# A change to a kernel

A Trainium2 kernel in raw Bass. Each change is traced through the code before it is run; then its result is given, and at the end why.

## The inputs

From the reference program:

~~~python
kernel_name = 'mk_seq_postln_d2_jaxref_r4_7f6b8a'
~~~

The reference program's inputs, by name, type and shape:

~~~text
L0_attn_x: float32 [2, 1024, 512]
L0_attn_wq: float32 [512, 512]
L0_attn_wk: float32 [512, 512]
L0_attn_wv: float32 [512, 512]
L0_attn_wo: float32 [512, 512]
L0_attn_lambda_q1: float32 [16]
L0_attn_lambda_k1: float32 [16]
L0_attn_lambda_q2: float32 [16]
L0_attn_lambda_k2: float32 [16]
L0_attn_subln_w: float32 [32]
L0_ffn_gate_w: int32 [2048, 512]
L0_ffn_gate_scale: float32 [2048]
L0_ffn_up_w: int32 [2048, 512]
L0_ffn_up_scale: float32 [2048]
L0_ffn_down_w: int32 [512, 2048]
L0_ffn_down_scale: float32 [512]
L1_attn_Wq: float32 [512, 512]
L1_attn_Wk: float32 [128, 512]
L1_attn_Wv: float32 [128, 512]
L1_attn_Wo: float32 [512, 512]
L1_attn_lambda_q1: float32 [16]
L1_attn_lambda_k1: float32 [16]
L1_attn_lambda_q2: float32 [16]
L1_attn_lambda_k2: float32 [16]
L1_attn_ln_w: float32 [32]
L1_ffn_weight: float32 [512, 512]
L1_ffn_scale_weight: float32 [512]
L1_ffn_bias: float32 [512]
~~~

## The kernel

This version passes the check below. Parts that the changes do not touch are left out, as marked.

~~~python
import math
from contextlib import ExitStack
import concourse.bass as bass
from concourse import mybir
F32 = mybir.dt.float32
BF16 = mybir.dt.bfloat16
I32 = mybir.dt.int32
F32R = mybir.dt.float32r
ALU = mybir.AluOpType
ACT = mybir.ActivationFunctionType
AX = mybir.AxisListType
ds = bass.ds
P = 128
B, T, D = 2, 1024, 512
TOK = B * T
KD = D // P
CH = 512
NCH = TOK // CH
NT = TOK // P
HD = 16
VD = 2 * HD
NH = D // VD
KV_HEADS = 4
PARTS = 2
FFN = 2048
FT = FFN // P
Q_PART = [0, 0, 1]
K_PART = [0, 1, 0]
SROWS = len(Q_PART) * HD
FROWS = SROWS + 2
HALF = P // 2
STACK_LOADS = 2 * (len(Q_PART) + len(K_PART))
KT = T // P
QC = T // CH
QPC = CH // P
HEADS = B * NH
# ... lines 37 to 42 left out
LAST_LAG = 6
# ... lines 44 to 53 left out
PAIR_RING = 4
# ... lines 55 to 59 left out
PART_BUFFERS = 3
EARLY_UNITS = 4
LOAD_SLOTS = 6
class Layer:
    def __init__(self, name, k_dims, v_dims, causal, pattern, first_pairs, copied_after):
# ... lines 65 to 67 left out
        self.units = NCH * (self.q_tiles + self.k_tiles)
# ... lines 69 to 71 left out
        self.joint = not causal
        self.ring = RING - 1 if self.joint else RING
        self.prob_ring = JOINT_PRING if self.joint else PRING
        if self.joint:
            self.steps = [(qc, kt, 0) for kt in range(KT) for qc in range(QC)]
        else:
            self.steps = [(qc, kt, max(0, kt - QPC * qc) * P)
                          for qc in range(QC) for kt in range(QPC * (qc + 1))]
        self.rounds = KT if self.joint else len(self.steps)
        self.outputs = 3 if self.joint else QC
        self.pairs = []
        for qt in range(KT):
            keys = (qt + 1) * P if causal else T
            for kc in range(-(-keys // CH)):
                self.pairs.append((qt, kc, min(CH, keys - kc * CH), causal and kc == qt // QPC))
        self.masking = [u for u, x in enumerate(self.pairs) if x[3]]
# ... lines 88 to 95 stand in the diff
            if item[0] == "pair":
                self.bank_at["maxima", *item[1:], 0], self.bank_at["maxima", *item[1:], 1] = bank, bank + 1
                fills += 1
                self.filled_at["maxima", *item[1:], 0] = self.filled_at["maxima", *item[1:], 1] = fills
                bank += 2
            elif item[0] in ("maxima", "shift", "turn"):
                fills += 1
                self.bank_at[item], self.filled_at[item] = bank, fills
                bank += 1
        self.user = [x for x, _ in sorted(self.bank_at.items(), key=lambda x: x[1])]
        reduced = 0
        for item in self.user:
            if item[0] == "turn" and self.joint:
                self.freed_at[item] = 2 * (item[1] + 1)
            else:
                reduced += 1
                self.freed_at[item] = reduced
    def projections(self):
        MT = self.q_tiles + self.k_tiles
# ... lines 115 to 138 stand in the diff
            at = done[name][sub]
            done[name][sub] += 1
            if at < HEADS * size:
                out.append((name, *divmod(at, size), sub))
        for _ in range(HEADS):
            for what in self.pattern:
                if what in "SUV":
                    for _ in range(2 if what == "S" else 1):
                        take("score", S, 0 if done["score"][0] == done["score"][1] else 1)
                elif what in "PQR":
                    for sub in {"P": (0, 1), "Q": (0,), "R": (1,)}[what]:
                        take("maxima", U, sub)
                elif what == "X" and done["shift"] < HEADS:
                    out.append(("shift", done["shift"]))
                    done["shift"] += 1
                elif what == "D" and first_skipped:
                    first_skipped -= 1
                elif what == "D":
                    out.append(("ones", *divmod(done["ones"], ONES_ROUNDS)))
                    done["ones"] += 1
                    if done["ones"] % ONES_ROUNDS == 0:
                        turns.append(done["ones"] // ONES_ROUNDS - 1)
                elif what == "T" and turns and self.joint:
                    n = turns.pop(0)
                    out += [("turn", n, 0), ("turn", n, 1)]
                elif what == "T" and turns:
                    out.append(("turn", *turns.pop(0)))
                elif what == "W":
                    n, s = divmod(done["sum"], self.rounds)
                    out.append(("sum", n, s))
                    done["sum"] += 1
                    if not self.joint and s in self.qc_last:
                        turns.append((n, self.qc_last.index(s)))
        if self.joint:
            out += [("ones", *divmod(i, ONES_ROUNDS)) for i in range(done["ones"], HEADS * ONES_ROUNDS)]
            return out + [("turn", HEADS - 1, 0), ("turn", HEADS - 1, 1)]
        return out + [("turn", *t) for t in turns]
    def masked_before(self, n, u):
        at = self.masking.index(u)
        return (n, self.masking[at - 1]) if at else (n - 1, self.masking[-1])
    def v_column(self, n):
        tile = (n // NH) * KT
        col = (n % NH) * VD if self.v_dims == D else ((n % NH) // (NH // KV_HEADS)) * VD
        return tile, col
# ... lines 183 to 189 stand in the diff
    def __init__(self, ctx, nc, name, size):
        self.nc, self.name = nc, name
        self.offset = -(-nc.sbuf_base // SBUF_ALIGN) * SBUF_ALIGN
        self.whole = ctx.enter_context(nc.sbuf_tensor(name, [P, size], F32))
    def taken_by(self, user, shape, dtype, at=0):
        return self.nc.alloc_sbuf_tensor_at(f"{self.name}_{user}", shape, dtype, offset=self.offset + 4 * at)
class Split:
    def __init__(self, hi, lo):
# ... lines 198 to 205 left out
def wait_from_first(engine, semaphore, count):
    if not isinstance(count, int) or count > 0:
        engine.wait_ge(semaphore, count)
def attention_phase(nc, L, xT, q_parts_d, k_parts_d, v_sb, attn_area, w_first, neg_lambda, C, early_q, early_k, mean_sq, wo, norm_w,
                    loads, w_d=None, x_stage=None, xT_d=None, more_prob=()):
    S, U, KH, MT = len(L.steps), len(L.pairs), L.k_heads, L.q_tiles + L.k_tiles
    PAIRS = HEADS // 2
    widths = [D, L.k_dims, L.v_dims]
    first_load = xT_d is not None
    attn = attn_area.whole
    with ExitStack() as ctx:
        sb = lambda n, s, d: ctx.enter_context(nc.sbuf_tensor(f"{L.name}_{n}", s, d))
        ps = lambda n, s, d: ctx.enter_context(nc.psum_tensor(f"{L.name}_{n}", s, d))
        sem = lambda n: ctx.enter_context(nc.semaphore(f"{L.name}_{n}"))
        w_at = [KD * sum(widths[:i]) for i in range(3)]
        staged = [attn_area.whole[:, w_first + at:w_first + at + KD * x].rearrange("p (k n) -> p k n", k=KD)
                  for at, x in zip(w_at, widths)]
        w_area = Area(ctx, nc, f"{L.name}_w_hi", max(KD * sum(widths), PRING * 2 * CH + 2 * CH + 4 * QPC * VD + KT * VD))
# ... lines 224 to 226 left out
        part_room = [sb(f"part{r}", [P, PARTS, CH], F32R) for r in range(PART_BUFFERS)]
        part = [[room[:, i, :] for i in range(PARTS)] for room in part_room]
        q = [early_q] + [xT.hi[:, 2 * (i % 2):2 * (i % 2) + 2, (i // 2) * T:(i // 2 + 1) * T] for i in range(PAIR_RING)]
        k = [early_k] + [xT.lo[:, 2 * (i % 2):2 * (i % 2) + KH, (i // 2) * T:(i // 2 + 1) * T] for i in range(PAIR_RING)]
        prob = [w_area.taken_by(f"prob{i}", [P, 2, CH], F32, i * 2 * CH) for i in range(PRING)]
        prob += more_prob
        half_size = (4 if L.joint else 2) * QPC * VD
        sums = w_area.taken_by("sums", [P, 2, CH], F32, PRING * 2 * CH)
        half = w_area.taken_by("half", [P, 4, QPC, VD] if L.joint else [P, QPC, 2, VD], F32, PRING * 2 * CH + 2 * CH)
        ones_rows = attn_area.taken_by(f"{L.name}_ones_rows", [2, T], F32R, NT * D - T)
        ones = sb("ones", [P, VD], F32)
        maxima = sb("maxima", [P, 2, 2 * KT, 2], F32)
        shift = sb("shift", [P, 2 * KT], F32)
        shift_rows = [sb(f"shift_rows{i}", [2 * KT, P], F32R) for i in range(2)]
        if L.causal:
            masked_scores = [sb(f"masked_scores{i}", [P, CH], BF16) for i in range(2)]
            mask, mask_made, masked = sb("mask", [P, CH], F32), sem("mask_made"), sem("masked")
# ... lines 244 to 248 left out
        pairs = [room[:, :, :].bitcast(F32) for room in part_room]
        w_in = x_in = 3 * [None]
        if first_load:
            w_in, x_in = [None, sem("w_in1"), sem("w_in2")], [None] + [sem(f"x_in{c}") for c in range(1, NCH)]
            pool_hi, pool_lo = sem("pool_hi"), sem("pool_lo")
        split_hi, split_lo = sem("split_hi"), sem("split_lo")
        qk_done, v_done, v_kept = sem("qk_done"), sem("v_done"), sem("v_kept")
        part_hi, part_lo = sem("part_hi"), sem("part_lo")
# ... lines 257 to 262 stand in the diff
        shift_made, shift_copied = sem("shift_made"), sem("shift_copied")
        out_recip, out_kept = sem("out_recip"), sem("out_kept")
        if L.joint:
            paired, ones_summed, ones_copied = sem("paired"), sem("ones_summed"), sem("ones_copied")
            turn_copied = sem("turn_copied")
        loaded, squared, averaged, wo_ready = sem("loaded"), sem("squared"), sem("averaged"), sem("wo_ready")
        squares = w_area.taken_by("squares", [P, KT, VD], F32, PRING * 2 * CH + 2 * CH + half_size)
        wo_stage, wo_split = wo
        block = ctx.enter_context(nc.Block())
        jobs = [(staged[0][:, i, :], w[0][:, i, :], None) for i in range(KD)]
        if first_load:
            jobs += [(x_stage[:, i, 0:CH], xT[:, i, 0:CH], None) for i in range(KD)]
        qk_jobs = len(jobs)
        jobs += [(staged[1][:, i, :], w[1][:, i, :], w_in[1]) for i in range(KD)]
        jobs += [(staged[2][:, i, :], w[2][:, i, :], w_in[2]) for i in range(KD)]
# ... lines 278 to 320 stand in the diff
                    for i in range(2):
                        row = HALF * sub + SROWS + i
                        sp.dma_start(q[slot(n // 2)][row:row + 1, n % 2, :].bitcast(F32),
                                     shift_rows[i][sub * KT:(sub + 1) * KT, :].bitcast(F32)).then_inc(shift_in, 16)
            def load_w(i):
                sp.dma_start(staged[i], w_d[i].rearrange("(k p) n -> p k n", p=P)).then_inc(w_in[i], 16)
            def load_x(c):
                cols = slice(c * CH, (c + 1) * CH)
                sp.dma_start(x_stage[:, :, cols], xT_d.rearrange("(k p) n -> p k n", p=P)[:, :, cols]
                             ).then_inc(x_in[c], 16)
            def store(u):
                c, m = L.tile[u]
                dst, mm, dims = (q_parts_d, m, D) if m < L.q_tiles else (k_parts_d, m - L.q_tiles, L.k_dims)
                first = (c // QC) * (dims // HD) + mm * (P // HD)
                sp.wait_ge(part_lo, u + 1)
# ... lines 336 to 344 stand in the diff
                for c in range(1, NCH):
                    load_x(c)
# ... lines 347 to 369 stand in the diff
            pool.memset(ones_rows[:, :].bitcast(F32), 1.0).then_inc(ready, 1)
            if L.causal:
                pool.memset(mask[:, :], 0.0).then_inc(mask_made, 1)
                pool.wait_ge(mask_made, 1)
                pool.affine_select(out=mask[:, CH - P:CH], in_=mask[:, CH - P:CH], compare_op=ALU.is_ge, fill=MASKED,
                                   base=0, pattern=[[-1, P]], channel_multiplier=1).then_inc(mask_made, 1)
            if first_load:
                for c in range(1, NCH):
                    pool.wait_ge(x_in[c], 16)
                    for i in range(KD):
                        at = (slice(None), i, slice(c * CH, (c + 1) * CH))
# ... lines 381 to 386 stand in the diff
                    pool.wait_ge(wo_ready, step)
                elif loads:
                    pool.wait_ge(loaded, 16 * len(loads))
                    pool.wait_ge(summed, HEADS // 2 * L.rounds)
                if what == 0:
                    op = pool.tensor_scalar(wo_stage[:, k, :], wo_stage[:, k, :], norm_w, 1.0 - LAMBDA_INIT, ALU.mult,
                                            ALU.mult)
                elif what == 1:
# ... lines 395 to 414 left out
            def add_pair(n, s):
                i = pair_index(n, s)
                room, step = i % PART_BUFFERS, n * S + s
                if i < PART_BUFFERS:
                    pool.wait_ge(stored[room], 16 * PARTS * len(range(room, L.units, PART_BUFFERS)))
                else:
                    m, p = divmod((i - PART_BUFFERS) // QC, PAIRED)
                    pool.wait_ge(ones_summed, m * ONES_ROUNDS + p + 1)
                pool.wait_ge(exped, 2 * (step + 1))
                pool.tensor_tensor(pairs[room], prob[(step - QC) % L.prob_ring][:, :, :], prob[step % L.prob_ring][:, :, :],
                                   ALU.add).then_inc(paired, 1)
            for n in range(HEADS):
                for s in range(S):
                    if L.joint and L.steps[s][1] % 2 and L.steps[s][1] < 2 * PAIRED:
                        add_pair(n, s)
                    for m in range(max(n - 1, 0), n + 1):
                        if L.joint and (2 * (m * S + S - 1) + 1 + L.copied_after[2]) // 2 == n * S + s:
                            finish(m)
                    if diagonal(s):
                        off = L.steps[s][2]
                        part = prob[(n * S + s) % L.prob_ring][:, :, off:off + P]
                        pool.wait_ge(exped, 2 * (n * S + s + 1))
                        pool.affine_select(out=part, in_=part, compare_op=ALU.is_ge, fill=0.0, base=0,
                                           pattern=[[0, 2], [1, P]], channel_multiplier=-1).then_inc(masked, 1)
                if loads and HEADS // 2 < n <= HEADS // 2 + 3 * KD:
                    prepare_wo(n - HEADS // 2 - 1)
# ... lines 441 to 444 left out
            if L.joint:
                finish(HEADS - 1)
        @block.tensor
        def _(pe):
            def take_bank(item):
                if L.bank_at[item] < L.ring:
                    return
                older = L.user[L.bank_at[item] - L.ring]
                if older[0] == "turn" and L.joint:
                    pe.wait_ge(turn_copied, L.freed_at[older])
                else:
                    pe.wait_ge(freed, L.freed_at[older])
            def pair(n, u, subs=(0, 1)):
                qt, kc, keys, _ = L.pairs[u]
# ... lines 459 to 464 stand in the diff
                    filling = pe.matmul(p_ring[:, L.bank_at["maxima", n, u, sub] % L.ring, 0:keys],
                                        q[i][rows, n % 2, qt * P:(qt + 1) * P],
                                        k[i][rows, L.k_head(n), kc * CH:kc * CH + keys], start=True, stop=True)
                filling.then_inc(filled, 1)
            def turn_shift(n):
                pe.wait_ge(shift_made, n + 1)
                take_bank(("shift", n))
                pe.matmul(p_ring[0:2 * KT, L.bank_at["shift", n] % L.ring, 0:P], shift[:, :], C.ident[:, :], start=True,
                          stop=True).then_inc(filled, 1)
            def score(n, s, sub):
                qc, kt, off = L.steps[s]
                i, at = slot(n // 2), 2 * (n * S + s) + sub
                if at < SCORE_BANKS:
                    pe.wait_ge(v_kept, NT - WORK_BANKS + 1 + at)
# ... lines 479 to 482 left out
                rows = slice(HALF * sub, HALF * sub + FROWS)
                pe.matmul(p_score[:, at % SCORE_BANKS, off:CH], k[i][rows, L.k_head(n), kt * P:(kt + 1) * P],
                          q[i][rows, n % 2, qc * CH + off:(qc + 1) * CH], start=True, stop=True).then_inc(scored, 1)
            def sum_up(n, s):
                qc, kt, off = L.steps[s]
                step = n * S + s
                first, final = kt == 0, s == L.qc_last[qc]
                if step == 0:
                    pe.wait_ge(v_kept, NT)
                if first and n + qc:
                    pe.wait_ge(out_copied, QC * n + qc)
# ... lines 494 to 499 left out
                for sub in range(2):
                    for i, lhs in enumerate((v, ones[:, :])):
                        r0 = (2 * sub + i) * VD
                        summing = pe.matmul(p_out[r0:r0 + VD, off:CH], lhs, prob[step % L.prob_ring][:, sub, off:CH],
                                            start=first, stop=final)
                summing.then_inc(summed, 1)
            def sum_values(n, kt):
                if n == kt == 0:
                    pe.wait_ge(v_kept, NT)
                if n and kt == 0:
                    pe.wait_ge(out_copied, n)
                pe.wait_ge(exped, 2 * (n * S + QC * (kt + 1)))
                tile, col = L.v_column(n)
                v = v_sb[:, (tile + kt) * L.v_dims + col:(tile + kt) * L.v_dims + col + VD]
                for sub in range(2):
                    for qc in range(QC):
                        r0 = (2 * sub + qc) * VD
                        summing = pe.matmul(p_out[r0:r0 + VD, :], v, prob[(n * S + QC * kt + qc) % L.prob_ring][:, sub, :],
                                            start=kt == 0, stop=kt == KT - 1)
                summing.then_inc(summed, 1)
            def sum_ones(n, p):
# ... lines 521 to 523 left out
                if p < PAIRED:
                    pe.wait_ge(paired, QC * (n * PAIRED + p + 1))
                else:
                    pe.wait_ge(exped, 2 * (n * S + QC * (kt + 1)))
                for sub in range(2):
                    for qc in range(QC):
                        r0 = (2 * sub + qc) * VD
                        if p < PAIRED:
                            added = pairs[(QC * (n * PAIRED + p) + qc) % PART_BUFFERS]
                        else:
                            added = prob[(n * S + QC * kt + qc) % L.prob_ring]
                        summing = pe.matmul(p_ones[r0:r0 + VD, :], ones[:, :], added[:, sub, :],
                                            start=p == 0, stop=p == ONES_ROUNDS - 1)
                summing.then_inc(ones_summed, 1)
            def turn(n, qc):
                if not L.joint:
                    pe.wait_ge(out_copied, QC * n + qc + 1)
                elif qc == 0:
# ... lines 542 to 549 left out
            def wait_work_bank(*item):
                ahead = L.work_ahead[item]
                if ahead and ahead[0] == "unit":
                    pe.wait_ge(part_lo, ahead[1] + 1)
                elif ahead:
                    pe.wait_ge(v_kept, ahead[1] + 1)
            def unit(u):
# ... lines 557 to 563 left out
                wait_work_bank("unit", u)
                lhs, mm = (w[0], m) if m < L.q_tiles else (w[1], m - L.q_tiles)
                product(pe, p_work[:, L.work_at["unit", u], :],
                        [(lhs[:, i, mm * P:(mm + 1) * P], xT[:, i, c * CH:(c + 1) * CH]) for i in range(KD)]
                        ).then_inc(qk_done, 1)
            def values(t):
# ... lines 570 to 572 left out
                product(pe, p_work[:, L.work_at["values", t], 0:L.v_dims],
                        [(xT[:, i, t * P:(t + 1) * P], w[2][:, i, :]) for i in range(KD)]).then_inc(v_done, 1)
            pe.wait_ge(ready, 3)
            for what, *at in L.items:
                if what == "unit":
                    unit(*at)
                elif what == "values":
                    values(*at)
                elif what == "pair":
                    pair(*at)
                elif what == "maxima":
                    pair(*at[:2], at[2:])
                elif what == "score":
                    score(*at)
                elif what == "sum" and L.joint:
                    sum_values(*at)
                elif what == "ones":
                    sum_ones(*at)
                elif what == "sum":
                    sum_up(*at)
                elif what == "turn":
# ... lines 594 to 597 left out
        def _(act):
            def copy_out(n, qc):
                act.wait_ge(summed, n * S + L.qc_last[qc] + 1)
# ... lines 601 to 613 left out
            def square(n):
                tiles = attn[:, :].rearrange("p (t c) -> p t c", c=D)
                rows = slice((n // NH) * KT, (n // NH + 1) * KT)
# ... lines 617 to 619 left out
                act.activation(squares[:, :, :], tiles[:, rows, (n % NH) * VD:(n % NH + 1) * VD], ACT.Square
# ... lines 621 to 627 left out
            def exp(n, s, sub):
                qc, kt, off = L.steps[s]
                step = n * S + s
                at = 2 * step + sub
                act.wait_ge(scored, at + 1)
                if step >= L.prob_ring and L.joint:
                    m, older = divmod(step - L.prob_ring, S)
# ... lines 635 to 640 left out
                elif step >= L.prob_ring:
                    act.wait_ge(summed, step - L.prob_ring + 1)
                act.activation(prob[step % L.prob_ring][:, sub, off:CH], p_score[:, at % SCORE_BANKS, off:CH], ACT.Exp,
                               scale=HD ** -0.5).then_inc(exped, 1)
# ... lines 645 to 648 left out
            for what, *at in L.items:
                if what == "unit":
                    u = at[0]
                    act.wait_ge(qk_done, u + 1)
                    if u >= PART_BUFFERS:
                        act.wait_ge(stored[u % PART_BUFFERS], 16 * PARTS * (u // PART_BUFFERS))
                    act.activation(part[u % PART_BUFFERS][0][:, :], p_work[:, L.work_at["unit", u], :], ACT.Copy
                                   ).then_inc(part_hi, 1)
                elif what == "values":
                    t = at[0]
                    act.wait_ge(v_done, t + 1)
# ... lines 660 to 663 left out
            for n in range(HEADS):
                for qc, s in enumerate(L.qc_last if not L.joint else (S - 1,) * 3):
                    at = 2 * (n * S + s) + 1 + L.copied_after[qc]
                    copies.setdefault(min(at, 2 * HEADS * S - 1), []).append((n, qc))
            for at in range(2 * HEADS * S):
                exp(*divmod(at // 2, S), at % 2)
                for n, which in copies.get(at, []):
                    if not L.joint:
                        copy_out(n, which)
                    elif which == 0:
                        copy_values(n)
                    elif which == 1:
# ... lines 676 to 678 left out
                if at % (2 * S) == (S // 2 if L.joint else S) and at >= 2 * S * behind:
                    square(at // (2 * S) - behind)
            for n in range(HEADS - behind, HEADS):
                square(n)
        @block.vector
        def _(dve):
            def reduce(n, u, subs=(0, 1)):
                qt, kc, keys, masking = L.pairs[u]
                if u == 0 and n >= 2:
                    dve.wait_ge(shift_made, n - 1)
                for sub in subs:
                    dve.wait_ge(filled, L.filled_at["maxima", n, u, sub])
                    to = maxima[:, n % 2, sub * KT + qt, kc:kc + 1]
                    scores = p_ring[:, L.bank_at["maxima", n, u, sub] % L.ring, 0:keys]
                    if masking:
# ... lines 694 to 696 left out
                        if before:
                            dve.wait_ge(freed, L.freed_at["maxima", before[0], before[1], sub])
# ... lines 699 to 702 left out
            def make_shift(n):
                dve.wait_ge(freed, max(L.freed_at["maxima", n, U - 1, sub] for sub in range(2)))
                if n:
                    dve.wait_ge(filled, L.filled_at["shift", n - 1])
                dve.tensor_reduce(shift[:, :], maxima[:, n % 2, :, :], AX.X, ALU.max, negate=True).then_inc(shift_made, 1)
            def copy_shift(n):
                turned = p_ring[0:2 * KT, L.bank_at["shift", n] % L.ring, 0:P]
                dve.wait_ge(filled, L.filled_at["shift", n])
# ... lines 711 to 718 left out
            def keep(n, qc):
                kept, bank = QC * n + qc, L.bank_at["turn", n, qc]
                dve.wait_ge(filled, L.filled_at["turn", n, qc])
                cols = p_ring[:, bank % L.ring, :].rearrange("p (b s w) -> p b s w", b=QPC, s=2)
                if kept:
                    dve.wait_ge(out_kept, kept)
                dve.reciprocal(recip[:, :, :, 0], cols[:, :, :, VD]).then_inc(out_recip, 1)
                dve.wait_ge(out_recip, kept + 1)
# ... lines 727 to 741 left out
            def average(n):
                rows = slice((n // NH) * KT, (n // NH + 1) * KT)
                dve.wait_ge(squared, n + 1)
                dve.tensor_reduce(mean_sq[:, rows, n % NH:n % NH + 1], squares[:, :, :], AX.X, ALU.add).then_inc(averaged, 1)
            dve.memset(ones[:, :], 1.0).then_inc(ready, 1)
            dve.memset(maxima[:, :, :, :], -3e38).then_inc(ready, 1)
            dve.wait_ge(ready, 3)
# ... lines 749 to 751 left out
            for what, *at in L.items:
                if what == "unit":
                    u = at[0]
                    dve.wait_ge(part_hi, u + 1)
                    dve.tensor_tensor(part[u % PART_BUFFERS][1][:, :], p_work[:, L.work_at["unit", u], :],
                                      part[u % PART_BUFFERS][0][:, :], ALU.subtract).then_inc(part_lo, 1)
                elif what == "pair":
                    reduce(*at)
                    if at[1] == U - 1:
                        make_shift(at[0])
                elif what == "maxima":
                    reduce(*at[:2], at[2:])
                    if at[1] == U - 1 and L.bank_at[what, *at] > L.bank_at[what, *at[:2], 1 - at[2]]:
# ... lines 765 to 772 stand in the diff
                elif what == "turn":
# ... lines 774 to 780 stand in the diff
        for lag, f in stages:
            if live(i - lag):
                f(i - lag, (par - lag) % 2)
    for i in range(written_out):
        step(i, i % 2, lambda t: t >= 0)
    if written_out < NT:
        with engine.Fori(0, (NT - written_out) // 2, 1) as j:
            for par in range(2):
                step(2 * j + (written_out + par), par)
    for i in range(NT, NT + max(lag for lag, _ in stages)):
        step(i, i % 2, lambda t: t < NT)
# ... lines 792 to 797 left out
def mix_phase(nc, name, attn, mean_sq, wo, x, xT, C, loads, first=None, last=None, rows=()):
    with ExitStack() as ctx:
        sb = lambda n, s, d: ctx.enter_context(nc.sbuf_tensor(f"{name}_{n}", s, d))
        ps = lambda n, s, d: ctx.enter_context(nc.psum_tensor(f"{name}_{n}", s, d))
        sem = lambda n: ctx.enter_context(nc.semaphore(f"{name}_{n}"))
        inv_rms = sb("inv_rms", [P, NT, NH], F32)
# ... lines 804 to 815 left out
        loaded, rooted, inverted, scaled, prepared = (sem("loaded"), sem("rooted"), sem("inverted"), sem("scaled"),
                                                      sem("prepared"))
        turned, turned_hi, turned_lo, projected = sem("turned"), sem("turned_hi"), sem("turned_lo"), sem("projected")
        added, stat1, stat2, std_done, rstd_done, offset_done, y_done = (
            [sem(f"{n}{i}") for i in range(norms)]
            for n in ("added", "stat1", "stat2", "std_done", "rstd_done", "offset_done", "y_done"))
        y_turned, y_hi, y_lo = sem("y_turned"), sem("y_hi"), sem("y_lo")
        if rows:
            rows_in = sem("rows_in")
        if last:
            last_done, biased, stored = sem("last_done"), sem("biased"), sem("stored")
# ... lines 827 to 829 left out
        def _(sp):
            for dst, src in rows:
                sp.dma_start(dst, src).then_inc(rows_in, 16)
            for dst, src in loads:
                sp.dma_start(dst, src).then_inc(loaded, 16)
            if last:
                for t in range(NT):
                    sp.wait_ge(y_done[1], t + 1)
                    sp.dma_start(last.out_d[t * P:(t + 1) * P, :], x[:, t, :]).then_inc(stored, 16)
                sp.wait_ge(stored, 16 * NT)
            sp.wait_ge(loaded, 16 * len(loads))
        @block.gpsimd
        def _(pool):
# ... lines 843 to 851 left out
            def prepare_first(i):
                real, hi, lo = first.area.whole, first.w.hi, first.w.lo
# ... lines 854 to 857 left out
                if i < 3:
                    piece = slice(i * GW, (i + 1) * GW)
                    op = pool.tensor_scalar(real[:, piece], real[:, piece].bitcast(I32), 1.0, -ZERO_POINT, ALU.mult,
                                            ALU.add)
                elif i < 3 + GT:
                    piece = slice(2 * GW + (i - 3) * D, 2 * GW + (i - 2) * D)
                    op = pool.tensor_tensor(real[:, piece], real[:, piece], first.d_scale, ALU.mult)
                elif i < 6 + GT:
                    piece = slice((i - 3 - GT) * GW, (i - 2 - GT) * GW)
                    op = pool.tensor_copy(hi[:, piece], real[:, piece])
                else:
                    piece = slice((i - 6 - GT) * CH, (i - 5 - GT) * CH)
                    op = pool.tensor_tensor(lo[:, piece], real[:, piece], hi[:, piece], ALU.subtract)
                op.then_inc(prepared, 1)
            def prepare_last(i):
                what, k = divmod(i, KD)
# ... lines 874 to 879 left out
                elif what == 1:
# ... lines 881 to 887 left out
            pieces = (6 + GT + 3 * GW // CH) if first else 0
            for t in range(NT + LAST_LAG):
                if t < NT:
                    normalise_heads(t)
                if first and 2 <= t < NT:
                    for i in range((t - 2) * pieces // (NT - 2), (t - 1) * pieces // (NT - 2)):
# ... lines 894 to 897 left out
                if last and 0 <= t - LAST_LAG + 1 < NT:
                    add_bias(t - LAST_LAG + 1)
        @block.vector
        def _(dve):
# ... lines 902 to 938 left out
            later = ((LAST_LAG + 1, scalars(1)), (LAST_LAG, add(1))) if last else ()
            if rows:
                dve.wait_ge(rows_in, 16 * len(rows))
            tile_pipeline(dve, (3, scalars(0)), (1, rest_of_turned), (5, rest_of_y), (2, add(0)), *later,
                          written_out=MIX_WRITTEN_OUT)
        @block.scalar
        def _(act):
# ... lines 946 to 966 left out
            later = ((LAST_LAG + 1, deviation(1)), (LAST_LAG + 1, normalise(1))) if last else ()
            tile_pipeline(act, (3, deviation(0)), (1, turned_value), (5, y_value), (3, normalise(0)), *later,
                          written_out=MIX_WRITTEN_OUT)
        @block.tensor
        def _(pe):
# ... lines 972 to 995 left out
            later = ((LAST_LAG, project_last),) if last else ()
            tile_pipeline(pe, (2, project), (4, turn_y), (0, turn), *later, written_out=NT)
def convert_weights(pool, area, done=None):
    for i in range(3):
        piece = area.whole[:, i * GW:(i + 1) * GW]
        converted = pool.tensor_scalar(piece, piece.bitcast(I32), 1.0, -ZERO_POINT, ALU.mult, ALU.add)
        if done is not None:
            converted.then_inc(done, 1)
def ffn_group_loads(stage, weights, g):
    gate, up, down = weights
    cut = lambda i, **sizes: stage[:, i * GW:(i + 1) * GW].rearrange("p (k n) -> p k n", **sizes)
    return [(cut(0, k=KD), gate[:, :, ds(g * (GT * P), GT * P)]), (cut(1, k=KD), up[:, :, ds(g * (GT * P), GT * P)]),
            (cut(2, k=GT), down[:, ds(g * GT, GT), :])]
def ffn_phase(nc, weights, areas, first_w, d_scale, room, scales, x, xT, C, loads):
    name = "ffn"
    with ExitStack() as ctx:
        sb = lambda n, s, d: ctx.enter_context(nc.sbuf_tensor(f"{name}_{n}", s, d))
        ps = lambda n, s, d: ctx.enter_context(nc.psum_tensor(f"{name}_{n}", s, d))
        sem = lambda n: ctx.enter_context(nc.semaphore(f"{name}_{n}"))
# ... lines 1015 to 1017 left out
        cut = lambda i, part, **sizes: Split(*(a[:, part * GW:(part + 1) * GW].rearrange("p (k n) -> p k n", **sizes)
                                               for a in (w[i].hi, w[i].lo)))
# ... lines 1020 to 1032 left out
        loaded, w_in, w_real, w_scaled = sem("loaded"), sem("w_in"), sem("w_real"), sem("w_scaled")
        w_hi, w_lo, scales_ready = sem("w_hi"), sem("w_lo"), sem("scales_ready")
        g_done, u_done, silu_done = sem("g_done"), sem("u_done"), sem("silu_done")
        h_done, h_hi, h_lo = sem("h_done"), sem("h_hi"), sem("h_lo")
        d_done, added, stat1, stat2 = sem("d_done"), sem("added"), sem("stat1"), sem("stat2")
        std_done, rstd_done, offset_done, y_done = sem("std_done"), sem("rstd_done"), sem("offset_done"), sem("y_done")
        y_turned, y_hi, y_lo = sem("y_turned"), sem("y_hi"), sem("y_lo")
        block = ctx.enter_context(nc.Block())
        PREPARED = [[], [0], [1, 2], []]
        def over_groups(engine, group):
            group(0, 0)
            with engine.Fori(0, (GROUPS - 2) // 2, 1) as j:
# ... lines 1045 to 1048 left out
        def _(sp):
            def load(g, par):
                wait_from_first(sp, d_done, (g - 1) * (NCH * QPC))
                for dst, src in ffn_group_loads(stage[par], weights, g):
                    sp.dma_start(dst, src).then_inc(w_in, 16)
            for dst, src in loads:
                sp.dma_start(dst, src).then_inc(loaded, 16)
            load(1, 1)
            with sp.Fori(0, GROUPS // 2 - 1, 1) as j:
                for par in range(2):
                    load(2 * j + 2 + par, par)
            sp.wait_ge(loaded, 16 * len(loads))
            sp.wait_ge(w_in, 16 * 3 * (GROUPS - 1))
# ... lines 1062 to 1067 left out
        def _(pe):
            def gate_up(n, c, par):
                for i in range(GT):
                    m = n * GT + i
                    at = slice(c * CH, (c + 1) * CH)
# ... lines 1073 to 1078 left out
            def down(n, c, par, banks, turned=None):
                pe.wait_ge(h_lo, GT * n + GT)
                for t in range(QPC):
                    if turned is not None:
# ... lines 1083 to 1107 left out
        def _(act):
# ... lines 1109 to 1121 left out
            def prepare(g, par, i):
# ... lines 1123 to 1125 left out
                piece = slice(i * GW, (i + 1) * GW)
# ... lines 1127 to 1158 left out
        def _(dve):
# ... lines 1160 to 1175 left out
            def rest_of_y(u):
                at = slice(u * P, (u + 1) * P)
# ... lines 1178 to 1188 left out
            def add(n, c, final=False, turned=None):
                banks = 2 if final else QPC
                for t in range(QPC):
                    if turned is not None:
# ... lines 1193 to 1209 left out
            def prepare(g, par, i):
# ... lines 1211 to 1214 left out
                if i == 2:
                    wait_from_first(dve, w_real, 3 * g)
                    for k in range(GT):
                        cols = slice(2 * GW + k * D, 2 * GW + (k + 1) * D)
                        dve.tensor_tensor(real[par][:, cols], real[par][:, cols], d_scale[:, :], ALU.mult
                                          ).then_inc(w_scaled, 1)
                piece = slice(i * GW, (i + 1) * GW)
# ... lines 1222 to 1241 left out
def setup_phase(nc, C, lambdas, neg_lambda, norm_ws, norm_w, loads):
    with ExitStack() as ctx:
        sb = lambda n, s, d: ctx.enter_context(nc.sbuf_tensor(f"set_{n}", s, d))
        sem = lambda n: ctx.enter_context(nc.semaphore(f"set_{n}"))
        vec = sb("vec", [P, 2, 2, 2, HD], F32)
        prod = sb("prod", [P, 2, 2, HD], F32)
        dots = sb("dots", [P, 2, 2], F32)
        lam = sb("lam", [P, 2, 2], F32)
        v_in, rest_in = sem("v_in"), sem("rest_in")
        blank, products, exps = sem("blank"), sem("products"), sem("exps")
        block = ctx.enter_context(nc.Block())
        @block.sync
        def _(sp):
            for dst, src in loads:
                sp.dma_start(dst, src).then_inc(rest_in, 16)
            for l in range(2):
                for e in range(2):
                    for f in range(2):
                        sp.dma_start(vec[:, l, e, f, :], lambdas[l][2 * e + f].partition_broadcast(P)
                                     ).then_inc(v_in, 16)
                for i in range(P // VD):
                    sp.dma_start(norm_w[i * VD:(i + 1) * VD, l:l + 1], norm_ws[l].unsqueeze(1)).then_inc(rest_in, 16)
            sp.wait_ge(rest_in, 16 * (len(loads) + 2 * (P // VD)))
# ... lines 1265 to 1285 left out
def program(nc, A, out):
    dram = lambda n, s, d: nc.dram_tensor(n, s, d, kind="Internal").ap()
    q_parts = [dram(f"q_parts{l}", (B * D // HD, PARTS * HD, T), F32) for l in range(2)]
    k_parts = [dram(f"k_parts{l}", (B * L.k_dims // HD, PARTS * HD, T), F32) for l, L in enumerate((L0, L1))]
    x0 = A["L0_attn_x"].rearrange("b t d -> (b t) d")
    out = out.rearrange("b t d -> (b t) d")
    with ExitStack() as ctx:
        sb = lambda n, s, d: ctx.enter_context(nc.sbuf_tensor(n, s, d))
# ... lines 1294 to 1299 left out
        mean_sq = sb("mean_sq", [P, NT, NH], F32)
        x_area = Area(ctx, nc, "x", NT * D)
# ... lines 1302 to 1305 left out
        attn_area = Area(ctx, nc, "attn", NT * D)
# ... lines 1307 to 1319 left out
        with ExitStack() as layer:
            v_area = Area(layer, nc, "v_all0", NT * L0.v_dims)
            wo = (wo_stage, Split(v_area.taken_by("wo_hi", [P, KD, D], F32R), wo_area.taken_by("wo_lo0", [P, KD, D], F32R)))
            attention_phase(nc, L0, xT, q_parts[0], k_parts[0], v_area.whole, attn_area, 0, neg_lambda[0][:, 0:1], C,
# ... lines 1324 to 1326 left out
                            [(x_tiles[:, a:b, :], x0_tiles[:, a:b, :]) for a in range(0, NT, 4) for b in (a + 2,)]
                            + [(wo_stage, by_k(A["L0_attn_wo_T"]))], qkv0_w, x_stage, A["x_T"],
                            [x_area.taken_by(f"prob{i}", [P, 2, CH], F32, (2 * i + 1) * 2 * CH) for i in range(4)])
        with ExitStack() as layer:
# ... lines 1331 to 1338 left out
            mix_phase(nc, "mix0", attn, mean_sq, wo[1], x_tiles, xT, C,
                      loads + ffn_group_loads(ffn_areas[0].whole[:, :].bitcast(I32), w_gud, 0),
                      FirstGroup(ffn_areas[0], first_w, d_scale[:, :]),
                      rows=[(x_tiles[:, a:b, :], x0_tiles[:, a:b, :]) for a in range(2, NT, 4) for b in (a + 2,)])
            qkv1_loads, w_at = [], 2 * H_SIZE
            for w in ("Wq", "Wk", "Wv"):
                src = by_k(A[f"L1_attn_{w}_T"])
                width = KD * src.shape[2]
                qkv1_loads.append((attn[:, w_at:w_at + width].rearrange("p (k n) -> p k n", k=KD), src))
                w_at += width
            qkv1_loads.append((wo_stage, by_k(A["L1_attn_Wo_T"])))
            ffn_phase(nc, w_gud, ffn_areas, first_w, d_scale, attn_area, scales, x_tiles, xT, C, qkv1_loads)
        with ExitStack() as layer:
            wo1_hi = layer.enter_context(nc.sbuf_tensor("wo1_hi", [P, KD, D], F32R))
            v_sb = layer.enter_context(nc.sbuf_tensor("v_all1", [P, NT * L1.v_dims], F32))
# ... lines 1354 to 1376 left out
def kernel(**inputs):
# ... lines 1378 to 1388 left out
    A = {name: nc.dram_tensor(f"in_{name}", a.shape, mybir.dt.from_np(a.dtype), kind="ExternalInput").ap()
         for name, a in arrays.items()}
    out = nc.dram_tensor("out", (B, T, D), F32, kind="ExternalOutput").ap()
    program(nc, A, out)
    r = run_bass_kernel_spmd(nc, [{f"in_{name}": a for name, a in arrays.items()}], core_ids=[0])
    return r.results[0]["out"]
~~~

## The check

Each version is built for the chip and then run in the instruction-level simulator with its race detector on. The run must end, and the outputs must be finite and agree with the reference within bounds. A version can fail by a data race, a semaphore race, a deadlock, NaN or inf, wrong values, a read of memory that it has not written, or a refusal by the build. The simulator fills memory that was never written with NaN and refuses most reads of bytes that still belong to an earlier tile.

## Change 1, to the kernel above

~~~diff
--- before.py
+++ after.py
@@ -88,8 +88,15 @@
         self.qc_last = [max(s for s, x in enumerate(self.steps) if x[0] == qc) for qc in range(QC)]
         self.pattern, self.first_pairs, self.copied_after = pattern, first_pairs, copied_after
         self.items = self.projections() + self.heads()
-        later = [x[1] for x in self.items[self.items.index(("shift", 0)):] if x[0] == "unit"]
-        self.shift_store = later[1] if len(later) > 1 else None
+        self.early_shifts = first_pairs // len(self.pairs)
+        self.ahead = self.early_shifts - 1
+        self.shift_after, self.shift_at_end = {}, []
+        for n in range(self.early_shifts):
+            later = [x[1] for x in self.items[self.items.index(("shift", n)):] if x[0] == "unit"]
+            if len(later) > 1:
+                self.shift_after[later[1]] = n
+            else:
+                self.shift_at_end.append(n)
         self.filled_at, self.bank_at, self.freed_at = {}, {}, {}
         bank = fills = 0
         for item in self.items:
@@ -115,24 +122,28 @@
         work = []
         for c in range(NCH):
             work += [("unit", c * MT + m) for m in range(MT)] + [("values", c * QPC + t) for t in range(QPC)]
+        if self.joint:
+            first_values = work[MT:MT + QPC]
+            work[MT:MT + QPC + 2] = work[MT + QPC:MT + QPC + 2] + first_values
         self.work_at = {x: i % WORK_BANKS for i, x in enumerate(work)}
         self.work_ahead = {x: work[i - WORK_BANKS] if i >= WORK_BANKS else None for i, x in enumerate(work)}
-        out, at, shift_at = [], 0, None
-        start = MT + QPC + EARLY_UNITS - 1 + LOAD_SLOTS
+        out, at, shift_at = [], 0, {}
+        start = MT + 2 + LOAD_SLOTS if self.joint else MT + QPC + EARLY_UNITS - 1 + LOAD_SLOTS
         for i, item in enumerate(work):
             out.append(item)
-            if shift_at == i:
-                out.append(("shift", 0))
+            if i in shift_at:
+                out.append(("shift", shift_at[i]))
             while i >= start and at * (len(work) - start) < self.first_pairs * (i + 1 - start):
                 out.append(("pair", *divmod(at, len(self.pairs))))
                 at += 1
-                if at == len(self.pairs):
-                    shift_at = i + 1
+                if at % len(self.pairs) == 0:
+                    shift_at[i + 1] = at // len(self.pairs) - 1
         return out
     def heads(self):
         S, U = len(self.steps), len(self.pairs)
         ahead = SUM_LAG * (QC if self.joint else 1)
-        done = {"score": [ahead] * 2, "maxima": [self.first_pairs] * 2, "sum": 0, "ones": 0, "shift": 1}
+        done = {"score": [ahead] * 2, "maxima": [self.first_pairs] * 2, "sum": 0, "ones": 0,
+                "shift": self.first_pairs // len(self.pairs)}
         out, turns = [("score", *divmod(i, S), sub) for i in range(ahead) for sub in range(2)], []
         first_skipped = ONES_BEHIND
         def take(name, size, sub):
@@ -183,7 +194,7 @@
     def k_head(self, n):
         return n % 2 if self.k_heads == 2 else 0
 L0 = Layer("l0", D, D, False, "QRUWUQURUQDRUUUQRWUQUURQDRUUQRUWQUURUQWRUUQDXTWRUUUQRDQUURQUWRUUQURWQUURQUWRUU",
-           24, (6, 12, 26))
+           40, (6, 12, 26))
 L1 = Layer("l1", D // 4, D // 4, True, "PVRWSQVTQRVUVRWWWUUQRVQWRURWXQRUQUVWRUQVWUVURQRQWTQVRVUWWWQUV",
            20, (3, 2))
 class Area:
@@ -257,6 +268,9 @@
         stored = [sem(f"stored{r}") for r in range(PART_BUFFERS)]
         q_in = [sem(f"q_in{i}") for i in range(PAIR_RING + 1)]
         shift_in = sem("shift_in")
+        if L.joint:
+            k_in = sem("k_in")
+        POOL_LOADS = 16 * (STACK_LOADS // 2 + 2 * KH)
         ready = sem("ready")
         scored, exped, summed, out_copied = sem("scored"), sem("exped"), sem("summed"), sem("out_copied")
         filled, freed = sem("filled"), sem("freed")
@@ -278,43 +292,62 @@
         def pair_index(n, s):
             qc, kt, _ = L.steps[s]
             return (n * PAIRED + kt // 2) * QC + qc
+        def k_by_pool(p):
+            return L.joint and p < 3
         def slot(p):
             return 1 + (p - 1) % PAIR_RING if p else 0
         def pair_loaded(p):
             uses = (p - 1) // PAIR_RING + 1 if p else 1
+            if k_by_pool(slot(p)):
+                return 16 * (STACK_LOADS * uses - STACK_LOADS // 2)
             return 16 * (2 * KH + STACK_LOADS * uses)
         def diagonal(s):
             qc, kt, _ = L.steps[s]
             return L.causal and kt >= QPC * qc
         def selected(n, s):
             return n * sum(diagonal(i) for i in range(S)) + sum(diagonal(i) for i in range(s + 1))
+        def wait_for_slot(engine, p):
+            i = slot(p)
+            if p == 0:
+                wait_stored(engine, MT + 2)
+                engine.wait_ge(ready, 3)
+            elif p > PAIR_RING:
+                engine.wait_ge(scored, (p - PAIR_RING + 1) * 4 * S)
+            else:
+                wait_stored(engine, QC * MT)
+                engine.wait_ge(v_done, NT // B * ((i - 1) // 2 + 1))
+        def wait_stored(engine, units):
+            for r in range(PART_BUFFERS):
+                engine.wait_ge(stored[r], 16 * PARTS * len(range(r, units, PART_BUFFERS)))
+        def load_q(engine, p, sub, at):
+            i, first = slot(p), 4 * p + sub
+            rows = slice(HALF * sub + at * HD, HALF * sub + (at + 1) * HD)
+            kept = slice(Q_PART[at] * HD, (Q_PART[at] + 1) * HD)
+            engine.dma_start(q[i][rows, :, :].bitcast(F32), q_parts_d[first:first + 3:2, kept, :].rearrange("s r t -> r s t")
+                             ).then_inc(q_in[i], 16)
+        def load_k(engine, p, sub, at, landed=None):
+            i, first = slot(p), 4 * p + sub
+            rows = slice(HALF * sub + at * HD, HALF * sub + (at + 1) * HD)
+            kept = slice(K_PART[at] * HD, (K_PART[at] + 1) * HD)
+            heads = slice(first, first + 3, 2) if KH == 2 else slice(p, p + 1)
+            engine.dma_start(k[i][rows, :, :].bitcast(F32), k_parts_d[heads, kept, :].rearrange("s r t -> r s t")
+                             ).then_inc(landed or q_in[i], 16)
+        def load_ones(engine, p, sub, landed=None):
+            i = slot(p)
+            for h in range(KH):
+                engine.dma_start(k[i][HALF * sub + SROWS:HALF * sub + FROWS, h, :].bitcast(F32),
+                                 ones_rows[:, :].bitcast(F32)).then_inc(landed or q_in[i], 16)
         @block.sync
         def _(sp):
             def load(p):
-                i = slot(p)
-                if p == 0:
-                    wait_stored(MT + 2)
-                    sp.wait_ge(ready, 3)
-                elif p > PAIR_RING:
-                    sp.wait_ge(scored, (p - PAIR_RING + 1) * 4 * S)
-                else:
-                    wait_stored(QC * MT)
-                    sp.wait_ge(v_done, NT // B * ((i - 1) // 2 + 1))
+                wait_for_slot(sp, p)
                 for sub in range(2):
                     for at in range(len(Q_PART)):
-                        rows = slice(HALF * sub + at * HD, HALF * sub + (at + 1) * HD)
-                        kept = slice(Q_PART[at] * HD, (Q_PART[at] + 1) * HD)
-                        first = 4 * p + sub
-                        sp.dma_start(q[i][rows, :, :].bitcast(F32), q_parts_d[first:first + 3:2, kept, :].rearrange("s r t -> r s t")
-                                     ).then_inc(q_in[i], 16)
-                        kept = slice(K_PART[at] * HD, (K_PART[at] + 1) * HD)
-                        heads = slice(first, first + 3, 2) if KH == 2 else slice(p, p + 1)
-                        sp.dma_start(k[i][rows, :, :].bitcast(F32), k_parts_d[heads, kept, :].rearrange("s r t -> r s t")
-                                     ).then_inc(q_in[i], 16)
-                    if p <= PAIR_RING:
-                        for h in range(KH):
-                            sp.dma_start(k[i][HALF * sub + SROWS:HALF * sub + FROWS, h, :].bitcast(F32),
-                                         ones_rows[:, :].bitcast(F32)).then_inc(q_in[i], 16)
+                        load_q(sp, p, sub, at)
+                        if not k_by_pool(p):
+                            load_k(sp, p, sub, at)
+                    if p <= PAIR_RING and not k_by_pool(p):
+                        load_ones(sp, p, sub)
             def shift_row(n):
                 sp.wait_ge(shift_copied, 2 * (n + 1))
                 for sub in range(2):
@@ -336,9 +369,6 @@
                 for i in range(PARTS):
                     sp.dma_start(dst[first:first + P // HD, i * HD:(i + 1) * HD, (c % QC) * CH:(c % QC + 1) * CH],
                                  part[u % PART_BUFFERS][i][:, :].bitcast(F32)).then_inc(stored[u % PART_BUFFERS], 16)
-            def wait_stored(units):
-                for r in range(PART_BUFFERS):
-                    sp.wait_ge(stored[r], 16 * PARTS * len(range(r, units, PART_BUFFERS)))
             if first_load:
                 load_w(1)
                 load_w(2)
@@ -347,23 +377,24 @@
             for what, *at in L.items:
                 if what == "unit":
                     store(*at)
-                    if L.shift_store == at[0]:
-                        shift_row(0)
-                    if at[0] == MT + EARLY_UNITS - 1:
+                    if at[0] in L.shift_after:
+                        shift_row(L.shift_after[at[0]])
+                    if at[0] == (MT + 1 if L.joint else MT + EARLY_UNITS - 1):
                         load(0)
                 elif what == "values" and at[0] in (NT // B - 1, NT // B + QPC - 1):
                     load(1 + at[0] // (NT // B))
                 elif what == "score":
                     break
-            if L.shift_store is None:
-                shift_row(0)
-            wait_stored(L.units)
+            for n in L.shift_at_end:
+                shift_row(n)
+            wait_stored(sp, L.units)
             load(3)
             load(4)
-            for n in range(1, HEADS):
+            for n in range(L.early_shifts, HEADS):
                 shift_row(n)
-                if n >= 4 and n % 2 == 0 and n // 2 - 1 + PAIR_RING < PAIRS:
-                    load(n // 2 - 1 + PAIR_RING)
+                couple, odd = divmod(n - L.ahead, 2)
+                if couple >= 2 and not odd and couple - 1 + PAIR_RING < PAIRS:
+                    load(couple - 1 + PAIR_RING)
             sp.wait_ge(shift_in, 64 * HEADS)
         @block.gpsimd
         def _(pool):
@@ -381,6 +412,15 @@
                         pool.tensor_copy(xT.hi[at], x_stage[at]).then_inc(pool_hi, 1)
                         pool.wait_ge(pool_hi, (c - 1) * KD + i + 1)
                         pool.tensor_tensor(xT.lo[at], x_stage[at], xT.hi[at], ALU.subtract).then_inc(pool_lo, 1)
+            for p in range(3):
+                if k_by_pool(p):
+                    wait_for_slot(pool, p)
+                    if p:
+                        pool.wait_ge(k_in, POOL_LOADS * p)
+                    for sub in range(2):
+                        for at in range(len(K_PART)):
+                            load_k(pool, p, sub, at, k_in)
+                        load_ones(pool, p, sub, k_in)
             def prepare_wo(step):
                 k, what = divmod(step, 3)
                 if step > 0:
@@ -459,6 +499,8 @@
                 i = slot(n // 2)
                 if u == 0:
                     pe.wait_ge(q_in[i], pair_loaded(n // 2))
+                    if k_by_pool(n // 2):
+                        pe.wait_ge(k_in, POOL_LOADS * (n // 2 + 1))
                 for sub in subs:
                     take_bank(("maxima", n, u, sub))
                     rows = slice(HALF * sub, HALF * sub + SROWS)
@@ -765,8 +807,8 @@
                         make_shift(at[0])
                 elif what == "shift":
                     copy_shift(*at)
-                    if L.joint and at[0] >= 3:
-                        average(at[0] - 3)
+                    if L.joint and at[0] >= 3 + L.ahead:
+                        average(at[0] - 3 - L.ahead)
                 elif what == "turn" and L.joint:
                     if at[1]:
                         invert(at[0])
@@ -774,7 +816,7 @@
                     keep(*at)
                     if at[1] == QC - 1 and at[0]:
                         average(at[0] - 1)
-            for n in range(HEADS - 3 if L.joint else HEADS - 1, HEADS):
+            for n in range(HEADS - 3 - L.ahead if L.joint else HEADS - 1, HEADS):
                 average(n)
 def tile_pipeline(engine, *stages, written_out=WRITTEN_OUT):
     def step(i, par, live=lambda t: True):
~~~

### Trace

1. The hunks, in order.
- Layer: `shift_store` becomes `early_shifts`, `ahead`, `shift_after` and `shift_at_end`.
- `projections`: for a joint layer, two units move ahead of the first four values, and `start` changes. Several early shifts can now be emitted.
- `heads`: the shift counter starts at `first_pairs // len(self.pairs)`.
- L0: `first_pairs` goes from 24 to 40.
- `k_in` and `POOL_LOADS` are new. Loads of k and of the ones rows for p < 3 move from SP to GpSimd, and the q loads stay.
- SP: load(0) comes after unit MT+1. Early shift rows follow chosen units. The later-load index shifts by `ahead`.
- Pool: a new loop issues three sets of loads.
- PE `pair`: an added `k_in` wait.
- DVE: `average` is retied to `3 + L.ahead`, and the tail starts at `HEADS - 3 - L.ahead`.

2. Constants. L0 has MT=8, QPC=4, S=16, U=16, HEADS=32, and 40//16 gives early_shifts=2, ahead=1. L1 has 4·1+4·2=12 pairs, and 20//12 gives early_shifts=1, ahead=0, so its counts reduce to the former ones.

3. The reordered work. Entries 0-9 are units 0-9, 10-13 values 0-3, 14-19 units 10-15, 20-23 values 4-7, 24-31 units 16-23, 32-35 values 8-11, 36-43 units 24-31, 44-47 values 12-15. Units and values each stay ascending, so the `part_lo` and `v_kept` thresholds in `wait_work_bank` keep their meaning, and `work_ahead` is rebuilt from the new list.

4. Early pairs. start=8+2+6=16, and after item i, at=ceil(1.25·(i-15)). At i=28 it passes 16, so shift 0 follows item 29 (unit 21). At i=40 it reaches 32, so shift 1 follows item 41 (unit 29). At i=47 it is 40. Then `later` for shift 0 begins with 22, 23, and for shift 1 it is 30, 31. Hence `shift_after` = {23: 0, 31: 1}.

Could copy_shift(1) on DVE wait for shift row 0 while SP waits for DVE? SP reaches shift_row(0) after storing unit 23, long before unit 29 in DVE's order. No cycle there.

5. Load counts. Per slot, the pool issues 2·(3 k loads + 2 ones loads)=10, i.e. 160, equal to `POOL_LOADS`=16·(6+4) with KH=2. SP gives `q_in` six loads for p < 3: 96, matching 16·(12-6). For p=5 in slot 1: 6+12=18 loads, matching 16·(24-6). Could increments from two pool loads mix? `pool.wait_ge(k_in, POOL_LOADS * p)` precedes each later set, so a threshold is met by its own loads only.

6. Memory and order of the pool loads. p=0 waits for ten stored units and `ready` 3, which covers the memset of `ones_rows`. p=1 and p=2 wait for 16 stored units and v_done 8, so every product over xT columns 0-1023 has finished before `xT.lo` is overwritten. The pool's own splits of chunks 1 to 3 precede the loop and, besides its own `pool_hi`, need only `x_in`. No cast is made, and both sides are DRAM or SBUF, so SWDGE accepts the transfer. Where `early_q` and `early_k` lie is left out.

Pair (0,0) comes after unit 12 and needs only units 0-9 stored, so no cycle forms. Pair (2,0) comes after unit 29, and slot 1 can load once values 7 is done.

7. Heads. In iteration m the single X emits shift m+2, and Q and R begin at 40, so the offset of maxima to shift is unchanged. Head 2's maxima reuse parity 0 after `dve.wait_ge(shift_made, n - 1)`.

SP: load(5) follows shift_row(5), which is emitted in iteration 3, and waits for scored 128 (heads 0-3). Pair (10,0) comes in iteration 7. The last is load(15) at n=25. Shift rows for n=10 follow load(5), so head 2's rows are no longer read.

8. `average`. In mid-stream, shift m+2 runs average(m+2-4)=average(m-2) in iteration m. Formerly shift m+1 ran average(m+1-3)=average(m-2). Equal.

The end differs. `elif what == "X" and done["shift"] < HEADS` starts at 2, so X emits nothing in iterations 30 and 31. Shift 31 comes in iteration 29 and runs average(27). Formerly shift 31 came in iteration 30 and ran average(28). Now average(28) is in the tail, `range(HEADS - 3 - L.ahead, HEADS)` = 28..31, after every DVE item. Does anything need average(28) before those items can finish?

9. ACT runs `square(at // (2 * S) - behind)` at at%32 == 8. `behind` is defined in a left-out line, so the printed schedule must bound it. `copied_after` 26 puts the last copy of head n at 32n+31+26=32n+57, in iteration n+1 at 25. Pool `finish(n)` is placed at step 16n+28. Square of head n reads finished attn, so behind=1 would put it at 32(n+1)+8, before ACT's own copy; `behind` is at least 2.

With behind=3, average(m-2) at X of iteration m would wait for a square at exp 32(m+1)+8, step 16m+20. Before X the pattern holds 18 U (9 steps) and 4 W (8 steps summed). While DVE waits, PE runs out of ring banks soon after X. The unseen lag and ring sizes would have to be large to carry ACT 20 steps on, so behind=2 fits the printed schedule.

10. With behind=2, the last in-loop square is square(29) at 31·32+8=1000. `squares` is one buffer, written by ACT and read by `average` on DVE, so square(29) has to wait until average(28) has read it, i.e. averaged ≥ 29. The wait itself is in left-out lines 617-619, but a single buffer needs it, and `.then_inc(averaged, 1)` serves that purpose.

DVE reaches average(28) only after invert(30) and invert(31). Head 30's copies end at 32·30+57=1017 and head 31's at 1023, both on ACT behind exp 1000. `turn` on PE depends on those copies, and invert(31) on the turn and the sums of exps 1001-1023.

So ACT at 1000 waits for averaged 29, DVE holds averaged 28 and waits for the last turns, and the turns wait for ACT. Each engine has its own in-order stream joined only by semaphores, as the Trainium skill's architecture overview states, so nothing can pass. Formerly average(28) ran at X of iteration 30, before exp 1000 became necessary.

11. Weighing. Load counts, slot reuse and early shifts close. The fault is the drain: one X fewer emits a shift, and one average too many is left behind items that need ACT. It rests on behind=2 and the averaged wait, both inferred. If they hold, the cycle occurs on every schedule, in L0's last head. The forecast is a hang.

Verdict before the run: it deadlocks (chance of passing: 22 in 100).

### Result

The version deadlocked.

~~~text
DeadlockException: Deadlock detected!
simulate(): machine quiescent with 35 timeline(s) still parked — deadlock:
  core 0 I-13491: parked on SemWait { wait: SyncWait { sync_type: semaphore, id: 146, ant_name: Some("l0_averaged"), wait_mode: sem_ge_imm, wait_value: Some(29), wait_reg: None }, receive_overhead_ns: 8 }
  core 0 I-16277: parked on SemWait { wait: SyncWait { sync_type: semaphore, id: 134, ant_name: Some("l0_filled"), wait_mode: sem_ge_imm, wait_value: Some(1078), wait_reg: None }, receive_overhead_ns: 11 }
  core 0 I-16302: parked on SemWait { wait: SyncWait { sync_type: semaphore, id: 97, ant_name: Some("barrier_Pool_Activation_PE_DVE_SP_release"), wait_mode: sem_ge_imm, wait_value: Some(1), wait_reg: None }, receive_overhead_ns: 0 }
  core 0 I-1693: parked on SemWait { wait: SyncWait { sync_type: semaphore, id: 131, ant_name: Some("l0_exped"), wait_mode: sem_ge_imm, wait_value: Some(1006), wait_reg: None }, receive_overhead_ns: 35 }
  core 0 I-8891: parked on SemWait { wait: SyncWait { sync_type: semaphore, id: 131, ant_name: Some("l0_exped"), wait_mode: sem_ge_imm, wait_value: Some(1002), wait_reg: None }, receive_overhead_ns: 29 }
[cut]
~~~

## Trying a fix

Steps 8 to 10 found this fault. ACT needs `l0_averaged` 29 for square(29). The `l0_filled` 1078 wait is DVE's in invert(30): of 1080 fills, the last two are turn 31's. Average(28) stands behind it and must run before it, for instance directly after invert(29).

~~~diff
--- before.py
+++ after.py
@@ -813,9 +813,11 @@
                     if at[1]:
                         invert(at[0])
+                        if HEADS - 2 - L.ahead <= at[0] < HEADS - 2:
+                            average(at[0] - 1)
                 elif what == "turn":
                     keep(*at)
                     if at[1] == QC - 1 and at[0]:
                         average(at[0] - 1)
-            for n in range(HEADS - 3 - L.ahead if L.joint else HEADS - 1, HEADS):
+            for n in range(HEADS - 3 if L.joint else HEADS - 1, HEADS):
                 average(n)
 def tile_pipeline(engine, *stages, written_out=WRITTEN_OUT):
~~~

Turn 29 is emitted in iteration 30. Average(28) then needs only square(28), at exp 968, and releases square(29) at 1000 before DVE waits for turn 30. The tail keeps 29 to 31, so each head is averaged once and in order. L1 is untouched because the added range lies in the joint branch. The remaining risk is a fault after exp 1000, or in L1, that the hang hid; no new buffer or semaphore is added. Chance of passing: 88 in 100.

The patched version passed the check.

The pass confirms that running average(28) directly after `invert(29)` cures the deadlock; the patched version was not run on a chip. Moves ahead, GpSimd loads and early shifts all stay. Nothing of the change is given up, and average(0) to average(27) keep their tie to shifts. The body of `invert` and the waits of `square` are left out, so naming invert(30) and square(29) as the parked places is inferred. L1 needs no such mend: it already averages at turns.

## Why change 1 failed

A wait on an in-order engine stream holds everything behind it, so work that another engine needs first has to stand ahead of that wait. That follows from the engine model in the Trainium skill's architecture overview, and the same order would hang on a chip. Before the change, shift 31 came in iteration 30 and placed average(28) ahead of the last two heads' inverts.

The trace in hindsight. The forecast was right, by the real cause. Steps 8 and 10 decided it: the pattern runs out of shifts one iteration sooner, and average(28) lands in the tail. Steps 9 and 10 inferred `behind` = 2 and the wait inside `square` from left-out lines. The message confirms the wait, and the exped waits at 1002 and 1006 fit ACT stopping after exp 1000. The GpSimd loads, early shifts and slot reuse remain in the patched version, so its pass supports steps 4 to 7.

To carry over. When work is moved ahead by one more round and another task is timed by those items, trace the last rounds: the items run out sooner, and a task left for the tail may be needed by another engine before the tail is reached.
